# A change to a kernel

A Trainium2 kernel in raw Bass. Each change is traced through the code before it is run; then its result is given, and at the end why.

## The inputs

From the reference program:

~~~python
kernel_name = 'mk_decoder_preln_d2_seqx_r8_2ca469'
~~~

The reference program's inputs, by name, type and shape:

~~~text
x: float32 [8, 256, 256]
ctx_2048: float32 [8, 64, 256]
mask_BxSx4224_bf0: bool [8, 256, 528]
L0_attn_wq: float32 [256, 256]
L0_attn_bq: float32 [256]
L0_attn_wk: float32 [256, 256]
L0_attn_bk: float32 [256]
L0_attn_wv: float32 [256, 256]
L0_attn_bv: float32 [256]
L0_attn_wo: float32 [256, 256]
L0_attn_bo: float32 [256]
L0_xattn_wq: float32 [256, 256]
L0_xattn_wk: float32 [256, 256]
L0_xattn_wv: float32 [256, 256]
L0_xattn_wo: float32 [256, 256]
L0_ffn_router_weight: float32 [8, 256]
L0_ffn_w_in: float32 [8, 1024, 256]
L0_ffn_w_out: float32 [8, 256, 512]
L0_ffn_bias: float32 [256]
L1_attn_Wq: float32 [16, 256, 16]
L1_attn_bq: float32 [16, 16]
L1_attn_Wk: float32 [4, 256, 16]
L1_attn_bk: float32 [4, 16]
L1_attn_Wv: float32 [4, 256, 16]
L1_attn_bv: float32 [4, 16]
L1_xattn_Wq: float32 [256, 256]
L1_xattn_bq: float32 [256]
L1_xattn_Wkv: float32 [256, 512]
L1_xattn_bkv: float32 [512]
L1_xattn_Wp: float32 [256, 256]
L1_xattn_bp: float32 [256]
L1_ffn_w_router: float32 [256, 16]
L1_ffn_we1: float32 [16, 256, 128]
L1_ffn_we3: float32 [16, 256, 128]
L1_ffn_we2: float32 [16, 128, 256]
L1_ffn_ws1: float32 [256, 512]
L1_ffn_ws3: float32 [256, 512]
L1_ffn_ws2: float32 [512, 256]
~~~

## The kernel

This version passes the check below. Parts that the changes do not touch are left out, as marked.

~~~python
from contextlib import ExitStack
import numpy as np
import concourse.bass as bass
from concourse import mybir
F32 = mybir.dt.float32
BF = mybir.dt.bfloat16
I32 = mybir.dt.int32
ALU = mybir.AluOpType
ACT = mybir.ActivationFunctionType
AX = mybir.AxisListType.X
MAGIC = 12582912.0
BIG = 3.0e38
LN255 = float(np.log(255.0))
B, S, D, H, T = 8, 256, 256, 16, 16
class Signals:
# ... lines 16 to 20 left out
    def up(self, kind, *ix, by=1):
        if kind not in self.sem:
            self.sem[kind] = self.ctx.enter_context(self.nc.semaphore("s_" + kind))
# ... lines 24 to 30 left out
        return self.sem[kind], by
    def landing(self, kind, *ix):
        return self.up(kind, *ix, by=16)
    def at(self, kind, *ix):
        if any(type(i) is int and i < 0 for i in ix):
            return None
        if not self.building:
            return None
        return kind, self.value[(kind, *ix)]
class Queue:
    def __init__(self, e, sig, own):
        self.e, self.sig, self.seen, self.own, self.n = e, sig, {}, own, 0
    def wait_ge(self, *events):
        for ev in events:
            if ev is None:
                continue
            kind, v = ev
            if self.seen.get(kind, 0) < v:
                self.seen[kind] = v
                self.e.wait_ge(self.sig.sem[kind], v)
    def step(self):
        self.n += 1
        return self.sig.up(self.own, self.n)
    def chain(self):
        return self.sig.at(self.own, self.n) if self.n else None
class Tally:
# ... lines 57 to 60 left out
    iota = dma_start = indirect_dma_start = then_inc = wait_ge = same
    def value_load(self, *a, **k):
        return 0
class Banks:
    def __init__(self, sig):
        self.sig, self.of = sig, {}
# ... lines 67 to 73 left out
        before, self.until[b] = self.until[b], until
        self.of[key] = b
# ... lines 76 to 93 left out
def decoder(nc, I, out):
    with ExitStack() as ctx:
        sig = Signals(nc, ctx)
        up, landing, at = sig.up, sig.landing, sig.at
        banks = Banks(sig)
        def sb(name, shape, dt=F32):
            return ctx.enter_context(nc.sbuf_tensor(name, shape, dt))
        PS = [ctx.enter_context(nc.psum_tensor(f"ps{i}", [128, 512], F32)) for i in range(8)]
        PB = [p[:, :].bitcast(BF) for p in PS]
        x = sb("x", [128, T, D])
        xnT = sb("xnT", [128, 2, T * 128])
        xn = sb("xn", [128, 2, D])
# ... lines 106 to 118 left out
        W = sb("W", [128, 24576])
        ctxT = sb("ctxT", [128, 2, 512])
        ctxNw = sb("ctxN", [128, 8 * D])
        ctxV, ctxQ = ctxNw[:, 0:1024].rearrange("p (c d) -> p c d", c=4), halves(ctxNw[:, 1024:2048])
        work = sb("work", [128, 9700])
        SM = sb("SM", [128, 5392])
        RS = 2048 + 128
        XW = D + 8
        XS = [nc.dram_tensor("xs_scratch0", (8 * RS + 128, D), F32, kind="Internal").ap(),
              nc.dram_tensor("xs_scratch1", (16 * RS + 128, XW), F32, kind="Internal").ap()]
        YS = [nc.dram_tensor("ys_scratch0", (39 * 128, D), F32, kind="Internal").ap(),
              nc.dram_tensor("ys_scratch1", (512 + 4 * S * B, D), F32, kind="Internal").ap()]
        small = Work(SM, 0, 5136)
        w_att = [halves(small(1536)), halves(W[:, 18464:19232])]
        b_qk = [small(4), W[:, 19232:19235]]
        b_v = [small(256), W[:, 19235:19299]]
        w_o0, b_o0 = halves(small(512)), small(256)
        w_xa, w_r0, b_m0 = halves(small(2048)), halves(small(16)), small(256)
        w_kq, w_vo = w_xa[:, :, 256:512], w_xa[:, :, 512:768]
# ... lines 138 to 144 left out
        zt256, sloti = SM[:, 5136:5392], work[:, 9364:9365].bitcast(I32)
        xall = [work[:, 5604:9700].rearrange("p (t n) -> p t n", t=T), W[:, 19616:19616 + T * XW].rearrange("p (t n) -> p t n", t=T)]
        zt1 = W[:, 19616 + T * XW:19616 + (T + 1) * XW]
        yt = [W[:, 19616 + 4 * D * i:19616 + 4 * D * i + 4 * D] for i in range(4)]
        ext_i, seq_i, seq = aux[:, 0:64].bitcast(I32), aux[:, 64:144].bitcast(I32), aux[:, 144:224]
        Lg = [work[:, 5476:5604].rearrange("p (t n) -> p t n", t=T), ctxNw[:, 1608:1864].rearrange("p (t n) -> p t n", t=T)]
        kM = SM[:, 0:4096].bitcast(BF).rearrange("p (h n) -> p h n", h=H)
        Vq = ctxNw[:, 1024:1536].bitcast(BF).rearrange("p (c n) -> p c n", c=4)
        sv = ctxNw[:, 1536:1540]
        def rows_of(name):
            return I[name].rearrange("(k p) n -> p k n", p=128)
        def spread(name):
            v = I[name]
            return bass.AP(v.tensor, v.offset, [[0, 128]] + [list(p) for p in v.ap])
        def pair_mms(q, out_, pairs, start=True):
            n = len(pairs)
            for i, (l, r) in enumerate(pairs):
                mm = q.e.matmul(out_, l, r, start=start and i == 0, stop=i == n - 1, skip_group_check=True)
            return mm
        def x_ready(s, t):
            return [at("x" if t < 2 else "x1" if t < 8 else "x2", 0) if s == 0 else None,
                    at("x_a0", t) if s == 1 else None, at("x_c0", t) if s == 2 else None,
                    at("x_e", 0, t, 1) if s == 3 else None, at("x_a1", t) if s == 4 else None,
# ... lines 168 to 170 left out
        def normed(s, t):
            return xall[0 if s == 2 else 1][:, t, 0:D] if s in (2, 5) else xn[:, t % 2, :]
# ... lines 173 to 184 left out
        def ln_norm1(q, s, t, base=()):
# ... lines 186 to 188 left out
            q.wait_ge(at("rstd", s, t), at("ve", s, t), *base)
            q.e.tensor_scalar(normed(s, t), x[:, t, :], mv[:, t, 0:1], rstd[:, t:t + 1],
                              ALU.subtract, ALU.mult).then_inc(*up("xn", s, t))
# ... lines 192 to 197 left out
        def ln_norm(q, s, p, base=()):
            for t in (2 * p, 2 * p + 1):
                ln_norm1(q, s, t, base)
        def ln_turn(q, s, p, ring):
# ... lines 202 to 206 left out
            for j in (0, 1):
                q.wait_ge(at("xn", s, 2 * p + j))
# ... lines 209 to 217 left out
        def router_mms(q, L, p, ring):
            NE, w = (8, w_r0) if L == 0 else (16, w_r1)
            b, free = banks.take(ring, ("lg", L, p), [("lgs", L, p)])
            q.wait_ge(at("xnT", 2 if L == 0 else 5, p), at("w_xa", "r") if L == 0 else at("w_m1r", "r"), *free)
            for j in (0, 1):
                mm = pair_mms(q, PS[b][:, NE * j:NE * j + NE], [(xnt(2 * p + j)[k], w[:, k, :]) for k in range(2)])
            mm.then_inc(*up("lg", L, p))
        def router_copy(q, L, p):
            NE = 8 if L == 0 else 16
            q.wait_ge(at("lg", L, p), *ends(1 if L == 0 else 4))
            q.e.copy(Lg[L][:, 2 * p:2 * p + 2, :], PS[banks.of["lg", L, p]][:, 0:2 * NE].rearrange("p (j e) -> p j e", j=2)).then_inc(
                *up("lgs", L, p))
        def ends(s):
# ... lines 231 to 237 left out
            if s == 3:
                return [at("down", 0, 38), at("u_t", 0, 38), at("up", 0, 38), at("x_t", 0, 38), at("x_b0", T - 1)] + y_stored(0)
            if s == 4:
                return [at("x_a1", T - 1), at("f1t", 1, B - 1, 1), at("ps2", 1, B - 1, 3, 2), at("pv", 1, B - 1, 3)]
# ... lines 242 to 248 stand in the diff
                if next(g[0], "end") == "end":
                    g.pop(0)
                n -= 1
        class Attention:
            def __init__(self, L):
# ... lines 254 to 270 left out
                self.rf = [aux[:, 512 * w:512 * w + 256 * m] for w, m in enumerate(self.MT)]
# ... lines 272 to 282 left out
                self.DQ = nc.dram_tensor(f"q_parts{L}", (2, 3, 128, 512), BF, kind="Internal").ap()
                self.DK = nc.dram_tensor(f"k_parts{L}", (2, 3, self.KR, 512 if L == 0 else 256), BF, kind="Internal").ap()
                self.rp, self.rs, self.r2, self.ro = (0, 1, 6), (2, 3), (4, 5), (7,)
                self.ln = 0 if L == 0 else 3
                self.base = lambda: ends(0 if L == 0 else 3)
# ... lines 288 to 290 left out
            def kinds(self, g, kind):
                return ([4 * g + 2 * kind, 4 * g + 2 * kind + 1], 256, 0) if kind < 2 else ([4 * g + i for i in range(4)], 128, 1)
            def pt(self, b, g, kind):
                return self.PT[(12 * b + 3 * g + kind) % 6]
            def beside(self, i, u, kv):
                if u >= 3 and i >= 0:
                    steps(kv)
# ... lines 298 to 316 left out
            def pe_scores(self, q, b, u):
# ... lines 318 to 320 left out
                q.wait_ge(at("stack", L, b, 5), at("rows", L, 2), at("consts", "all"), *free)
# ... lines 322 to 335 left out
            def pe_attend_s(self, q, b, g, kind):
# ... lines 337 to 344 left out
                q.e.matmul(ov[:, :, 0:128], idb[:, :], bc(maskK[:, :], 1, len(hs)), start=False, stop=True,
                           skip_group_check=True).then_inc(*up("ps2", L, b, g, kind))
# ... lines 347 to 379 left out
            def tensor(self, q):
                L, rp = self.L, self.rp
                kv = [kv_tensor(q, rp) if L == 1 else mix_tensor(q, rp)]
# ... lines 383 to 441 left out
            def dve_max(self, q, b, u):
                L = self.L
                j, h0, n, w = self.group(u)
                q.wait_ge(at("s1", L, b, u), *self.base())
# ... lines 446 to 457 left out
            def dve_fin1(self, q, b, j):
                L, e = self.L, q.e
                ov = heads(PS[banks.of["f1t", L, b, j]][:, :], 32)
                q.wait_ge(at("f1t", L, b, j), *self.base())
# ... lines 462 to 468 left out
            def vector(self, q):
# ... lines 470 to 476 left out
                q.wait_ge(*self.base())
# ... lines 478 to 519 left out
            def act_hi(self, q, b, w):
                L, P = self.L, self.MP[w]
                q.wait_ge(at("qk", L, b, w), at("wr", L, b - 1, 1), *self.w_in(), *self.base())
# ... lines 523 to 532 left out
            def act_mT(self, q, b):
                L = self.L
                q.wait_ge(at("fold", L, b), at("mrow", L, b - 1, 2), *self.base())
                q.e.copy(self.mT[0:48, :], PB[banks.of["fold", L, b]][0:48, 0:256]).then_inc(*up("mT", L, b))
            def act_exp(self, q, b, g, kind):
                L, n = self.L, 4 * b + g - 2
                q.wait_ge(at("ps2", L, b, g, kind), at("pv", L, n // 4, n % 4), *self.base())
                q.e.activation(self.pt(b, g, kind), PS[banks.of["ps2", L, b, g, kind]][:, :], ACT.Exp, scale=0.25).then_inc(
                    *up("exp", L, b, g, kind))
            def act_out(self, q, b, g):
                L = self.L
                q.wait_ge(at("pv", L, b, g), at("f1t", L, b - 1, 1), *self.base())
# ... lines 545 to 576 left out
            def pool_fin1(self, q, b, j):
                if self.L == 1:
                    t = 2 * b + j
                    q.wait_ge(at("On", 1, b, j), at("x_e", 0, t, 1), at("xn", 3, t))
                    q.e.tensor_tensor(x[:, t, :], x[:, t, :], self.On[j], ALU.add).then_inc(*up("x_a1", t))
            def pool_fin2(self, q, b, j):
                t = 2 * b + j
                q.wait_ge(*x_ready(0, t), at("w_o0", "b"), at("xn", 0, t))
                q.e.tensor_tensor(x[:, t, :], x[:, t, :], b_o0, ALU.add).then_inc(*up("xa0", t))
            def gpsimd(self, q):
# ... lines 587 to 594 left out
                q.wait_ge(*self.base())
# ... lines 596 to 614 left out
            def sp_rows(self, q):
                for i in range(3):
                    if self.L == 0:
                        q.e.dma_start(self.qw[i][96:102, :], I["c_rows"][0:6, :]).then_inc(*landing("rows", 0, 2 * i - 6))
                        q.e.dma_start(self.kw[i][96:105, :], I["c_rows"][6:15, :]).then_inc(*landing("rows", 0, i))
                    else:
                        q.e.dma_start(self.kw[i][96:99, :], I["c_rows"][12:15, 0:512]).then_inc(*landing("rows", 1, i))
            def sp_stack(self, q, b):
# ... lines 623 to 625 left out
                for c, made in enumerate(("hi", "mid", "lo")):
                    q.wait_ge(at(made, L, b, 0), at(made, L, b, 1))
                    q.e.dma_start(DQ[c], self.part[0][c]).then_inc(*landing("wr", L, b, c - 4))
                    q.e.dma_start(DK[c], self.part[1][c][0:self.MP[1], :]).then_inc(*landing("wr", L, b, c - 1))
                def rows(D, c, n):
# ... lines 631 to 633 left out
                for k, (slot, c) in enumerate(((0, 0), (1, 0), (2, 0), (3, 1), (4, 1), (5, 2))):
                    q.e.dma_start(ks[16 * slot:16 * slot + 16, :, :], rows(DK, c, 1)).then_inc(*landing("stack", L, b, k - 9))
                for k, (slot, n) in enumerate(((0, 3), (3, 2), (5, 1))):
                    q.e.dma_start(qs[16 * slot:16 * slot + 16 * n, :, :], rows(DQ, 0, n)).then_inc(*landing("stack", L, b, 3 + k))
            def sp_max(self, q, b):
                L, qs, NA = self.L, self.qs[b % 3], self.NA
                q.wait_ge(at("mT", L, b))
                for c in range(3):
                    q.e.dma_start(qs[NA + c:NA + c + 1, :, :], self.mT[16 * c:16 * c + 16, :]).then_inc(*landing("mrow", L, b, c))
# ... lines 643 to 689 left out
        class Cross0:
# ... lines 691 to 759 left out
            def vector(self, q):
# ... lines 761 to 765 left out
                experts[0].dve_rank_init(q)
                self.dve_front(q, 0)
                for b in range(B):
# ... lines 769 to 789 left out
                    if b > 1:
                        steps([experts[0].dve_rank_a(q, b - 2)], 99)
                    for j in range(2):
                        t, bk, o = 2 * b + j, banks.of["c0pv", b], 8 * j + 16 * (b % 2)
                        q.wait_ge(at("c0_pv", b), at("xn", 1, t), done)
                        e.scalar_tensor_tensor(out=x[:, t, :], in0=PS[bk][:, 256 * j:256 * j + 256], scalar=sm[:, o + 3:o + 4],
                                               in1=x[:, t, :], op0=ALU.mult, op1=ALU.add).then_inc(*up("x_c0", t))
                    if b > 1:
                        steps([experts[0].dve_rank_b(q, b - 2)], 99)
                steps([experts[0].dve_rank_a(q, B - 2)], 99)
                steps([experts[0].dve_rank_b(q, B - 2)], 99)
# ... lines 801 to 822 left out
            def gpsimd(self, q):
                self.pool_front(q, 0)
                for b in range(B):
                    if b:
                        ln_pow(q, 2, b - 1)
                    if b + 2 < B:
                        ln_pow(q, 1, b + 2)
                    if b + 1 < B:
# ... lines 831 to 844 stand in the diff
                    return w(T * n, dt).rearrange("p (t e) -> p t e", e=n)
                self.Sel, self.Ia, self.v8, self.w8, self.rep = te(wr), te(wr), te(wr, 8), te(wr, 8), te(wr, 8)
                self.selb = wr(T * NE // 2, BF).rearrange("p (t e) -> p t e", e=NE)
                self.cb = wr((T + 1) * NE // 2, BF).rearrange("p (t e) -> p t e", e=NE)
                self.base1 = wr(NE)
                self.idx = te(wr, K).bitcast(I32)
                self.G, self.Ib = te(wk), te(wk)
                self.s1 = wk(2 * T).rearrange("p (a t) -> p a t", a=2)
                if L == 0:
                    self.gk = ctxNw[:, 1544:1576].rearrange("p (t e) -> p t e", e=K)
                    self.idy = ctxNw[:, 1576:1608].rearrange("p (t e) -> p t e", e=K).bitcast(I32)
                else:
                    self.gk = te(wk, K)
                self.ce, self.cf, self.endt, self.shift = [wk(NE) for _ in range(4)]
                self.col, self.offrow = wk(2), wk(256)[0:1, :].bitcast(I32)
                self.tails = wk(NE)[0:1, :].bitcast(I32)
                self.offs, self.rows = self.offrow[:, 0:128], self.offrow[:, 128:256]
                self.XB = [wk(256 if L == 0 else XW) for _ in range(self.NX)]
                self.XT = [halves(wk(256)) for _ in range(2)]
                self.cmp = wk(NE)
                if L == 0:
                    self.YG = [SM[:, 4096 + 256 * i:4352 + 256 * i] for i in range(4)] + [ctxNw[:, 256 * i:256 * i + 256] for i in range(4)]
# ... lines 867 to 869 left out
                self.UT = [wk(HD) for _ in range(2)]
                self.YB = [wk(256) for _ in range(self.NY)]
                if L == 1:
# ... lines 873 to 879 stand in the diff
                self.ra, self.rt, self.ro = (0,), (5,), (6, 7)
                self.rsh, self.rso = (1, 2, 3, 4), (5, 6, 7)
                self.row_max = NE * RS
                self.ln = 2 if L == 0 else 5
                self.base = lambda: ends(2 if L == 0 else 5)
                self.w_in = lambda: [at("w_m0", "d")] if L == 0 else [at("w_m1", "1")]
            def pe_slots(self, q):
                L, NT, NC, HD = self.L, self.NT, self.NC, self.HD
                regs = {}
                for i in range(NT + 3):
                    if i < NT:
                        s = i
                        bk, free = banks.take(self.ra, ("x_t", L, s), [("xT", L, s)])
                        q.wait_ge(at(f"ld{s % self.NX}", L, s), *free)
                        for k in range(2):
                            mm = q.e.transpose(PS[bk][:, 128 * k:128 * k + 128], self.XB[s % self.NX][:, 128 * k:128 * k + 128], idf[:, :])
                        mm.then_inc(*up("x_t", L, s))
                    if 1 <= i <= NT:
# ... lines 898 to 905 left out
                        q.wait_ge(at("xT", L, s), at("plan", L, "offs"), *self.w_in())
                        regs[s] = q.e.value_load(self.offs[0:1, s:s + 1], min_val=0, max_val=7168 if L == 0 else 3840)
                        for c in range(n):
                            for k in range(2):
                                mm = q.e.matmul(PS[bks[c]][:, 0:N], self.XT[s % 2][:, k, :],
                                                w[:, k, bass.ds(regs[s] + 512 * c if c else regs[s], N)],
                                                start=k == 0, stop=k == 1, skip_group_check=True)
                        mm.then_inc(*up("up", L, s))
                    if 2 <= i <= NT + 1:
# ... lines 915 to 920 left out
                    if i >= 3:
# ... lines 922 to 925 left out
                        for c in range(NC):
                            mm = q.e.matmul(PS[bk][:, 0:256], self.UT[s % 2][:, 128 * c:128 * c + 128],
                                            w[:, bass.ds(regs[s] + 256 * c if c else regs[s], 256)],
# ... lines 929 to 932 left out
            def pe_rank(self, q, p, ring):
                L, NE = self.L, self.NE
                b, free = banks.take(ring, ("rank", L, p), [("rank_d", L, p)])
                q.wait_ge(at("sel", L, p), at("consts", "all"), *free)
                q.e.matmul(PS[b][:, 0:2 * NE], upb[:, :], self.selb[:, 2 * p:2 * p + 2, :].rearrange("p t e -> p (t e)"),
                           start=True, stop=False, skip_group_check=True)
                q.e.matmul(PS[b][:, 0:2 * NE], oneb[:, :], self.cb[:, 2 * p:2 * p + 2, :].rearrange("p t e -> p (t e)"),
# ... lines 940 to 946 stand in the diff
                router_mms(q, L, B - 1, self.rl)
                steps(shared, 2)
                self.pe_rank(q, B - 1, self.rl)
                b, free = banks.take(self.rl, ("tot", L), [("plan", L, "tot_d")])
                q.wait_ge(*free)
                q.e.matmul(PS[b][:, 0:NE], oneb[:, :], self.cb[:, T, :], start=True, stop=True).then_inc(*up("tot", L))
                steps(shared)
                b, free = banks.take(self.rl, ("row", L), [("plan", L, "offs")])
                q.wait_ge(at("plan", L, "col"), *free)
# ... lines 956 to 962 stand in the diff
                    ba, fa = banks.take(self.rsh, ("sh_a", blk, c), [("sh_s", blk, c)])
                    q.wait_ge(at("xnT", 5, 2 * blk), at("xnT", 5, 2 * blk + 1), *self.w_in(), *fa)
                    pair_mms(q, PS[ba][:, :], [(ws13[:, k, 128 * c:128 * c + 128], xs[k]) for k in range(2)]).then_inc(*up("sh_a", blk, c))
                    yield
                    bb, fb = banks.take(self.rsh, ("sh_b", blk, c), [("sh_m", blk, c)])
                    q.wait_ge(*fb)
                    pair_mms(q, PS[bb][:, :], [(ws13[:, k, 512 + 128 * c:640 + 128 * c], xs[k]) for k in range(2)]).then_inc(*up("sh_b", blk, c))
                    yield
                for i in range(4):
                    bk, free = banks.take(self.rso, ("sh_o", 4 * blk + i), [("x_s", 4 * blk + i)])
                    q.wait_ge(at("sh_m", blk, 3), *free)
                    mm = pair_mms(q, PS[bk][:, 0:256], [(self.sU[c][:, 128 * i:128 * i + 128], ws2[:, c, :]) for c in range(4)])
                    mm.then_inc(*up("sh_o", 4 * blk + i))
                    yield
            def tensor(self, q):
# ... lines 978 to 985 stand in the diff
                for i in range(self.NE):
                    e.memset(self.base1[:, i:i + 1], float(RS * i + 1)).then_inc(*q.step())
                e.memset(self.cb[:, 0, :], 0.0).then_inc(*q.step())
                e.memset(self.rep, BIG).then_inc(*up("rep", L))
            def dve_rank_a(self, q, p):
                L, e, K, Sel, v8, rep, lg = self.L, q.e, self.K, self.Sel, self.v8, self.rep, Lg[self.L]
# ... lines 992 to 996 left out
                e.tensor_copy(rep[:, ts, 0:K], v8[:, ts, 0:K]).then_inc(*q.step())
# ... lines 998 to 1011 left out
            def dve_rank_b(self, q, p):
# ... lines 1013 to 1015 left out
                e.tensor_tensor(Ia[:, ts, :], PS[banks.of["rank", L, p]][:, 0:2 * self.NE].rearrange("p (t e) -> p t e", t=2),
# ... lines 1017 to 1026 left out
                if L == 0:
                    e.tensor_scalar(self.idx[:, ts, :], w8[:, ts, 0:self.K], -1.0, None, ALU.add).then_inc(*up("idx", L, p))
                    return
                e.tensor_scalar(self.idx[:, ts, :], w8[:, ts, 0:self.K], -1.0, None, ALU.add).then_inc(*q.step())
                e.tensor_scalar(self.El, w8[:, ts, 0:self.K], 1.0 / RS, -0.5 - 0.5 / RS, ALU.mult, ALU.add).then_inc(*q.step())
                yield
                q.wait_ge(q.chain(), at("c1_z", 1))
                e.tensor_scalar(xall[1][:, ts, D:D + 4], self.El, MAGIC, MAGIC, ALU.add, ALU.subtract).then_inc(*up("idx", L, p))
            def dve_route(self, q):
                L, e, NE, K, NT = self.L, q.e, self.NE, self.K, self.NT
                G, Sel, Ia, Ib, v8, w8, lg = self.G, self.Sel, self.Ia, self.Ib, self.v8, self.w8, Lg[L]
                def do(inst):
                    inst.then_inc(*q.step())
# ... lines 1040 to 1046 stand in the diff
                steps([self.dve_rank_b(q, B - 1)], 99)
                ce, cf, endt = self.ce, self.cf, self.endt
                q.wait_ge(at("tot", L), *self.base())
                e.scalar_tensor_tensor(out=self.tails, in0=PS[banks.of["tot", L]][0:1, 0:NE], scalar=-1.0, in1=self.base1[0:1, :],
                                       op0=ALU.add, op1=ALU.add).then_inc(*up("plan", L, "tails"))
                e.tensor_scalar(ce, PS[banks.of["tot", L]][:, 0:NE], 1.0 / 128.0, 127.0 / 128.0 - 0.5 + 1.0 / 512.0, ALU.mult, ALU.add).then_inc(
                    *up("plan", L, "tot_d"))
                q.wait_ge(at("plan", L, "tot_d"))
# ... lines 1055 to 1057 left out
                while s < NE:
                    e.tensor_tensor(ot[:, s:NE], cu[:, s:NE], cu[:, 0:NE - s], ALU.add).then_inc(*q.step())
# ... lines 1060 to 1068 left out
                e.tensor_scalar(col[:, 0:1], col[:, 0:1], NE - 1.0, 1024.0 if L == 0 else 256.0, ALU.min, ALU.mult).then_inc(*q.step())
                do(e.tensor_scalar(ce, ce, -128.0, float(RS), ALU.mult, ALU.add))
                do(e.tensor_tensor(cv, cv, ce, ALU.mult))
                do(e.tensor_reduce(col[:, 1:2], cv, AX, ALU.add))
                e.scalar_tensor_tensor(out=col[:, 1:2], in0=slotc[:, :], scalar=128.0, in1=col[:, 1:2], op0=ALU.mult, op1=ALU.add).then_inc(
                    *up("plan", L, "col"))
                steps(shared)
                q.wait_ge(at("row", L))
                e.tensor_scalar(self.offrow, PS[banks.of["row", L]][0:1, 0:256], float(NE * RS), None, ALU.min).then_inc(*up("plan", L, "offs"))
                steps(shared)
                if L == 1:
                    do(e.tensor_tensor(self.cmpt, bc(cu, 1, NT), bc(seq[:, 0:NT], 2, NE), ALU.is_le))
# ... lines 1081 to 1093 stand in the diff
                L, e, NE, K = self.L, q.e, self.NE, self.K
                G, Sel, Ia, Ib, v8, w8, lg = self.G, self.Sel, self.Ia, self.Ib, self.v8, self.w8, Lg[L]
                e.tensor_tensor(lg, lg, v8[:, :, 0:1].to_broadcast([128, T, NE]), ALU.subtract).then_inc(*up("lg_d", L))
                yield
# ... lines 1098 to 1108 left out
                e.scalar_tensor_tensor(out=G, in0=G, scalar=1.0 if L == 0 else 0.8, in1=bc(self.s1[:, 1, :], 2, NE),
                                       op0=ALU.mult, op1=ALU.mult).then_inc(*q.step())
                yield
                for j in range(K):
                    q.wait_ge(q.chain())
                    e.tensor_tensor(Ib, Ia, w8[:, :, j:j + 1].to_broadcast([128, T, NE]), ALU.is_equal).then_inc(*q.step())
# ... lines 1115 to 1133 left out
                        yield
                q.wait_ge(q.chain())
                e.tensor_scalar(self.idy, w8[:, :, 0:K], -1.0, None, ALU.add).then_inc(*up("idy", L))
            def dve_slots(self, q):
# ... lines 1138 to 1156 stand in the diff
                if self.y_by(s) == by:
                    q.wait_ge(at("down", L, s), at(f"{stored[L]}{i}", s - self.NY), *self.base())
                    copy(self.YB[i], PS[banks.of["down", L, s]][:, 0:256]).then_inc(*up(by, L, s))
            def dve_shared(self, q, blk):
                for c in range(4):
                    q.wait_ge(at("sh_s", blk, c), at("sh_b", blk, c), at("sh_o", 4 * blk - 1), *self.base())
                    q.e.tensor_tensor(self.sU[c], self.sS[c % 2], PS[banks.of["sh_b", blk, c]][:, :], ALU.mult).then_inc(*up("sh_m", blk, c))
# ... lines 1164 to 1176 stand in the diff
                                             in1=x[:, t, :], op0=ALU.mult, op1=ALU.add).then_inc(*up("x_e", L, t, j))
            def vector(self, q):
# ... lines 1179 to 1200 stand in the diff
                        q.e.activation(Lg[L], Lg[L], ACT.Exp).then_inc(*up("lg_e", L))
                    if i < NT:
                        s = i
                        q.wait_ge(at("x_t", L, s), at("up", L, s - 2), *self.base())
                        q.e.copy(self.XT[s % 2], halves(PS[banks.of["x_t", L, s]][:, 0:256])).then_inc(*up("xT", L, s))
                    if 1 <= i <= NT:
                        s = i - 1
                        q.wait_ge(at("up", L, s), at("u_t", L, s - 2), *self.base())
                        q.e.activation(self.Ub[s % 2], PS[banks.of["up", L, s, 0]][:, 0:HD], ACT.Silu).then_inc(*up("silu", L, s))
# ... lines 1210 to 1217 stand in the diff
                    q.e.activation(self.sS[c % 2], PS[banks.of["sh_a", blk, c]][:, :], ACT.Silu).then_inc(*up("sh_s", blk, c))
                    yield
            def pool_scatter(self, q, p):
                L, K = self.L, self.K
                for t in (2 * p, 2 * p + 1):
                    for j in range(K):
                        q.wait_ge(at("idx", L, p), at("xn", self.ln, t))
                        q.e.indirect_dma_start(XS[L], bass.IndirectOffsetOnAxis(ap=self.idx[:, t, j:j + 1], axis=0),
                                               xall[L][:, t, :], None).then_inc(*landing("sc", L, t, j))
# ... lines 1227 to 1232 stand in the diff
                if L == 0:
                    q.wait_ge(*self.base())
                    q.e.memset(kM, 0.0).then_inc(*up("kM0"))
                    for t in range(T):
                        q.wait_ge(at("x_c0", t), at("w_xa", "r"), at("xn", 2, t))
                        q.e.tensor_tensor(x[:, t, :], x[:, t, :], b_m0, ALU.add).then_inc(*up("x_b0", t))
                else:
                    for n in range(self.NT):
                        q.wait_ge(at("y_d", L, n), at("place", L, n, 1))
                        q.e.indirect_dma_start(YS[1], bass.IndirectOffsetOnAxis(ap=self.dst[n % self.NY], axis=0),
                                               self.YB[n % self.NY], None).then_inc(*landing(f"su{n % self.NY}", n))
            def fetch(self, q, t):
                L, K = self.L, self.K
                q.wait_ge(*y_stored(L), at("sc", L, T - 1, K - 1), at("idy", L), at("x_b0", T - 1))
                q.wait_ge(at("x_e", L, t - 4, K - 1))
# ... lines 1248 to 1265 stand in the diff
                    if i + NX - 1 < NT:
                        load(i + NX - 1)
                    if i >= 3 and L == 0:
                        s = i - 3
                        q.wait_ge(at(self.y_by(s), L, s))
                        q.e.dma_start(YS[0][128 * s:128 * s + 128, :], self.YB[s % NY]).then_inc(*landing(f"st{s % NY}", s))
# ... lines 1272 to 1389 left out
        class Cross1:
# ... lines 1391 to 1515 left out
            def vector(self, q):
# ... lines 1517 to 1519 left out
                e.memset(zt1, 0.0).then_inc(*q.step())
                q.wait_ge(at("iota", 1))
                e.tensor_copy(seq, seq_i).then_inc(*q.step())
                e.tensor_copy(xall[1][:, :, D + 4:D + 8], ext_i.rearrange("p (t j) -> p t j", j=4)).then_inc(*up("c1_z", 1))
# ... lines 1524 to 1529 left out
                for i, (t, h) in enumerate(self.rounds):
# ... lines 1531 to 1539 left out
                    steps(queries)
# ... lines 1541 to 1556 left out
                    if h == 1 and self.ln5(t - 1) is not None:
                        rank.append(experts[1].dve_rank_a(q, self.ln5(t - 1)))
                    if h == 9 and self.ln5(t - 1) is not None:
                        rank.append(experts[1].dve_rank_b(q, self.ln5(t - 1)))
                    steps(rank)
# ... lines 1562 to 1572 left out
            def scalar(self, q):
                self.act_q3T(q, 0)
                for i, (t, h) in enumerate(self.rounds):
# ... lines 1576 to 1592 left out
                q.wait_ge(at("c1_mx", t, h), at("c1_sq", t), at("c1_exp", t - 1, h))
                q.e.tensor_scalar(self.nb[:, h:h + 1], self.mm[:, h:h + 1], self.nsq[t % 2][:, h:h + 1], LN255, ALU.mult, ALU.add).then_inc(
                    *up("c1_nb", t, h))
            def gpsimd(self, q):
                rows_out = []
                q.wait_ge(*ends(4))
                q.e.iota(ext_i, pattern=[[512, T], [1, 4]], base=512, channel_multiplier=4).then_inc(*q.step())
                q.e.iota(seq_i, pattern=[[1, 80]], base=0, channel_multiplier=0).then_inc(*up("iota", 1))
                self.pool_Q3(q, 0)
                for i, (t, h) in enumerate(self.rounds):
                    if 1 <= i < self.N + 1:
                        self.pool_nb(q, *self.unit(i - 1))
                    if h in (6, 7) and self.ln5(t) is not None:
                        ln_pow1(q, 5, 2 * self.ln5(t) + h - 6)
                    if h == 10 and t + 1 < T:
                        self.pool_Q3(q, t + 1)
                    if h == 11 and t < T:
                        q.wait_ge(at("x_a1", t), at("w_cr1", "bp"), at("xn", 4, t))
                        q.e.tensor_tensor(x[:, t, :], x[:, t, :], bp1, ALU.add).then_inc(*up("c1_xb", t))
                    if h in (12, 13) and self.ln4(t):
# ... lines 1613 to 1619 stand in the diff
        cross0, cross1 = Cross0(), Cross1()
        experts = [Experts(0), Experts(1)]
        def tensor_program(q):
            attention[0].tensor(q)
            cross0.tensor(q)
            experts[0].tensor(q)
            attention[1].tensor(q)
            cross1.tensor(q)
            experts[1].tensor(q)
        def vector_program(q):
# ... lines 1630 to 1638 left out
            e.memset(zt256, 0.0).then_inc(*up("consts", "z256"))
            q.wait_ge(at("iota"))
# ... lines 1641 to 1643 left out
            experts[0].vector(q)
            attention[1].vector(q)
            cross1.vector(q)
            experts[1].vector(q)
        def scalar_program(q):
            attention[0].scalar(q)
            cross0.scalar(q)
            experts[0].scalar(q)
            attention[1].scalar(q)
            cross1.scalar(q)
            experts[1].scalar(q)
        def gpsimd_program(q):
            q.e.iota(sloti, pattern=[[0, 1]], base=0, channel_multiplier=1).then_inc(*up("iota"))
            attention[0].gpsimd(q)
            cross0.gpsimd(q)
            experts[0].gpsimd(q)
            attention[1].gpsimd(q)
            cross1.gpsimd(q)
            experts[1].gpsimd(q)
        def sync_program(q):
            e = q.e
            xd, od = I["x"].rearrange("(t p) d -> p t d", p=128), out.rearrange("(t p) d -> p t d", p=128)
            def late(dst, src, *name):
                return lambda: e.dma_start(dst, src).then_inc(*landing(*name))
            e.dma_start(x[:, 0:2, :], xd[:, 0:2, :]).then_inc(*landing("x", 0))
            e.dma_start(W[:, 0:512], I["c_sq"]).then_inc(*landing("c", "sq"))
            e.dma_start(w_att[0], rows_of("w_att0")).then_inc(*landing("w_att", 0))
            e.dma_start(b_qk[0], I["b_qk0"]).then_inc(*landing("w_att", "qk"))
            e.dma_start(b_v[0], spread("b_v0")).then_inc(*landing("w_att", "b"))
            attention[0].sp_rows(q)
            e.dma_start(x[:, 2:8, :], xd[:, 2:8, :]).then_inc(*landing("x1", 0))
# ... lines 1675 to 1677 left out
            attention[0].sync(q, [
# ... lines 1679 to 1683 left out
                [late(XS[0][8 * RS:8 * RS + 128, :], zt256, "dummy", 0)],
                *[[w] for w in win]])
            q.wait_ge(*ends(1))
            e.dma_start(win0[:, 1, 4096:8192], win_d[:, 1, 4096:8192]).then_inc(*landing("w_m0", "c"))
            e.dma_start(wout0.rearrange("p (c n) -> p c n", c=32), I["w_out0"].rearrange("(c p) n -> p c n", p=128)).then_inc(*landing("w_m0", "d"))
            experts[0].sync(q)
            q.wait_ge(at("down", 0, 38))
            e.dma_start(w_att[1], rows_of("w_att1")).then_inc(*landing("w_at1", "w"))
            e.dma_start(b_qk[1], I["b_qk1"]).then_inc(*landing("w_at1", "qk"))
            e.dma_start(b_v[1], spread("b_v1")).then_inc(*landing("w_at1", "b"))
            attention[1].sp_rows(q)
            e.dma_start(wq1, rows_of("w_q1")).then_inc(*landing("w_cr1", "q"))
            e.dma_start(wkv, rows_of("w_kv1")).then_inc(*landing("w_cr1", "kv"))
            e.dma_start(wp1, rows_of("w_p1")).then_inc(*landing("w_cr1", "p"))
            e.dma_start(bq1, spread("b_q1")).then_inc(*landing("w_cr1", "bq"))
            e.dma_start(bkv, spread("b_kv1")).then_inc(*landing("w_cr1", "bkv"))
            e.dma_start(bp1, spread("b_p1")).then_inc(*landing("w_cr1", "bp"))
# ... lines 1701 to 1706 left out
            e.dma_start(we13, rows_of("we13")).then_inc(*landing("w_m1", "1"))
            q.wait_ge(at("c1_z", 1))
            e.dma_start(XS[1][16 * RS:16 * RS + 128, :], zt1).then_inc(*landing("dummy", 1))
            experts[1].sync(q)
            q.wait_ge(*y_stored(1), at("dummy", 1))
            for t in range(T + 4):
                q.wait_ge(at("x_e", 1, t - 4, 3))
                if t < T:
# ... lines 1715 to 1720 stand in the diff
        for name, program in programs.items():
            program(Queue(Tally(), sig, name))
        sig.build()
        banks.restart()
# ... lines 1725 to 1731 left out
def constants():
    i = np.arange(128)
    sq = np.zeros((128, 512), np.float32)
# ... lines 1735 to 1748 left out
    pos = np.arange(S, dtype=np.float32)
    rows = np.ones((15, H, S), np.float32)
    rows[3:6] = pos
    for c in range(3):
        rows[6 + c] = part(slopes[:, None] * pos[None, :])[c]
        rows[9 + c] = -part(slopes)[c][:, None]
    bits = (rows.reshape(15, H * S // 2, 2).view(np.uint32) >> 16).astype(np.uint32)
    return {"c_sq": sq, "c_rows": (bits[:, :, 0] | (bits[:, :, 1] << 16)).view(np.float32)}
_OUT = ((2048, 256), "float32")
def layout(inp):
# ... lines 1759 to 1762 left out
    order = np.arange(256).reshape(8, 2, 16).transpose(1, 2, 0).reshape(256)
# ... lines 1764 to 1777 left out
    m["b_qk1"] = c(cat([a["L1_attn_bq"].reshape(-1)[order], a["L1_attn_bk"].reshape(-1)[order1], np.zeros(64, np.float32)]).reshape(3, 128).T)
# ... lines 1779 to 1793 left out
    I = {k: nc.dram_tensor(f"in_{k}", v.shape, mybir.dt.from_np(v.dtype), kind="ExternalInput").ap()
         for k, v in arrays.items()}
# ... lines 1796 to 1799 left out
~~~

## The check

Each version is built for the chip and then run in the instruction-level simulator with its race detector on. The run must end, and the outputs must be finite and agree with the reference within bounds. A version can fail by a data race, a semaphore race, a deadlock, NaN or inf, wrong values, a read of memory that it has not written, or a refusal by the build. The simulator fills memory that was never written with NaN and refuses most reads of bytes that still belong to an earlier tile.

## Change 1, to the kernel above

~~~diff
--- before.py
+++ after.py
@@ -242,7 +242,7 @@
             return [at("x_c1", T - 1), at("c1_s", T - 1, H - 1), at("c1_ot", T - 1), at("c1_o", T - 1)]
         stored = ("st", "su")
         def y_stored(L):
-            NT, NY = ((39, 2), (79, 4))[L]
+            NT, NY = ((39, 2), (79, 6))[L]
             return [at(f"{stored[L]}{i}", (NT - 1 - i) // NY * NY + i) for i in range(NY)]
         def steps(g, n=1):
             while n and g:
@@ -831,14 +831,14 @@
                         self.pool_front(q, b + 1)
                     if b > 1:
                         steps([experts[0].pool_scatter(q, b - 2)], 99)
-                steps([experts[0].pool_scatter(q, B - 2)], 99)
+                experts[0].rows_out = [experts[0].pool_scatter(q, B - 2)]
         class Experts:
             def __init__(self, L):
                 self.L, self.rows_out = L, []
                 self.NE, self.K, self.NT, self.NC = (8, 2, 39, 4) if L == 0 else (16, 4, 79, 1)
                 NE, K, NT = self.NE, self.K, self.NT
                 self.HD = HD = 128 * self.NC
-                self.NX, self.NY = (3, 2) if L == 0 else (4, 4)
+                self.NX, self.NY = (3, 2) if L == 0 else (4, 6)
                 wr = Work(work, *((4640, 5476) if L == 0 else (8460, 9700)))
                 wk = Work(work, 0, 4640 if L == 0 else 8460)
                 def te(w, n=NE, dt=F32):
@@ -873,7 +873,7 @@
                     self.sU = [wk(512) for _ in range(4)]
                     self.sS = [wk(512) for _ in range(2)]
                     self.El, self.own = aux[:, 224:232].rearrange("p (t e) -> p t e", t=2), aux[:, 232:312]
-                    self.cmpt = wk(NT * NE).rearrange("p (t e) -> p t e", e=NE)
+                    self.cmpt = ctxNw[:, 0:NT * NE].rearrange("p (t e) -> p t e", e=NE)
                     self.dm, self.dst = [wk(5) for _ in range(self.NY)], [wk(1).bitcast(I32) for _ in range(self.NY)]
                 self.rl = (0, 1)
                 self.rh = (1, 2, 3, 4) if L == 0 else (1, 2, 3)
@@ -940,7 +940,7 @@
                            start=False, stop=True, skip_group_check=True).then_inc(*up("rank", L, p))
             def pe_route(self, q):
                 L, NE = self.L, self.NE
-                shared = [self.pe_shared(q, 0)] if L == 1 else []
+                shared = self.shared = [self.pe_shared(q, 0), self.pe_shared(q, 1)] if L == 1 else []
                 steps(shared, 4)
                 ln_turn(q, self.ln, B - 1, self.rl)
                 steps(shared)
@@ -956,7 +956,7 @@
                 for i in range(2):
                     mm = q.e.transpose(PS[b][0:1, 128 * i:128 * i + 128], self.col[:, i:i + 1], idf[:, :])
                 mm.then_inc(*up("row", L))
-                steps(shared, 99)
+                steps(shared, 9)
             def pe_shared(self, q, blk):
                 xs = [xnT[:, k, 512 * blk:512 * blk + 512] for k in range(2)]
                 for c in range(4):
@@ -978,8 +978,7 @@
                 self.pe_route(q)
                 self.pe_slots(q)
                 if self.L == 1:
-                    for blk in range(1, 4):
-                        steps([self.pe_shared(q, blk)], 99)
+                    steps(self.shared + [self.pe_shared(q, 2), self.pe_shared(q, 3)], 99)
             def dve_rank_init(self, q):
                 L, e = self.L, q.e
                 q.wait_ge(*ends(1 if L == 0 else 4))
@@ -1040,7 +1039,7 @@
                     q.wait_ge(q.chain())
                 ln_stats(q, self.ln, B - 1)
                 ln_norm(q, self.ln, B - 1, self.base())
-                shared = [self.dve_shared(q, 0)] if L == 1 else []
+                shared = [self.dve_shared(q, 0), self.dve_shared(q, 1)] if L == 1 else []
                 steps(shared)
                 steps([self.dve_rank_a(q, B - 1)], 99)
                 steps(shared)
@@ -1081,13 +1080,17 @@
                     e.tensor_reduce(self.own[:, 0:NT], self.cmpt, AX, ALU.add).then_inc(*q.step())
                     for i in range(self.NY):
                         e.tensor_scalar(self.dm[i][:, 4:5], slotc[:, :], 128.0 * i, None, ALU.add).then_inc(*q.step())
-                steps(shared, 99)
+                steps(shared, 7)
+                self.later = shared
             def dve_place(self, q, s):
                 L, i = self.L, s % self.NY
                 xb, dm = self.XB[s % self.NX], self.dm[i]
                 q.wait_ge(at(f"ld{s % self.NX}", L, s), q.chain())
                 q.e.scalar_tensor_tensor(out=dm[:, 0:4], in0=xb[:, D:D + 4], scalar=self.own[:, s:s + 1], in1=xb[:, D + 4:D + 8],
                                          op0=ALU.is_equal, op1=ALU.mult).then_inc(*up("place", L, s, 0))
+            def dve_dst(self, q, s):
+                L, i = self.L, s % self.NY
+                dm = self.dm[i]
                 q.wait_ge(at("place", L, s, 0), at(f"su{i}", s - self.NY))
                 q.e.tensor_reduce(self.dst[i], dm, AX, ALU.max).then_inc(*up("place", L, s, 1))
             def dve_gates(self, q):
@@ -1138,19 +1141,21 @@
                 L, NT, HD = self.L, self.NT, self.HD
                 gates = [self.dve_gates(q)]
                 for i in range(1, NT + 3):
-                    if L == 1 and i <= NT:
-                        self.dve_place(q, i - 1)
                     steps(gates)
                     if i <= NT:
                         s = i - 1
                         src = PS[banks.of["up", L, s, 1]][:, 0:HD] if L == 0 else PS[banks.of["up", L, s, 0]][:, HD:2 * HD]
                         q.wait_ge(at("silu", L, s))
                         q.e.tensor_tensor(self.Ub[s % 2], self.Ub[s % 2], src, ALU.mult).then_inc(*up("u", L, s))
+                        if L == 1:
+                            self.dve_place(q, s)
                     if 2 <= i <= NT + 1:
                         s = i - 2
                         q.wait_ge(at("u_t", L, s), at("down", L, s - 2), *self.base())
                         q.e.tensor_copy(self.UT[s % 2], PS[banks.of["u_t", L, s]][:, 0:HD]).then_inc(*up("uT", L, s))
                     if i >= 3:
+                        if L == 1:
+                            self.dve_dst(q, i - 3)
                         self.y_copy(q, i - 3, "y_d", q.e.tensor_copy)
             def y_copy(self, q, s, by, copy):
                 L, i = self.L, s % self.NY
@@ -1164,13 +1169,13 @@
                     yield
                 for i in range(4):
                     t = 4 * blk + i
-                    q.wait_ge(at("sh_o", t), at("xn", 5, t))
+                    q.wait_ge(at("sh_o", t), at("xn", 5, t), at("x_e", 1, t, 3) if t >= 12 else None)
                     q.e.scalar_tensor_tensor(out=x[:, t, :], in0=PS[banks.of["sh_o", t]][:, 0:256], scalar=0.2, in1=x[:, t, :],
                                              op0=ALU.mult, op1=ALU.add).then_inc(*up("x_s", t))
                     yield
             def add(self, q, t):
                 L, K = self.L, self.K
-                q.wait_ge(at(f"g{t % 4}", L, t, K - 1) if L == 0 else at(f"ld{t % 4}", 2, t), at("x_b0", t) if L == 0 else at("x_s", t))
+                q.wait_ge(at(f"g{t % 4}", L, t, K - 1) if L == 0 else at(f"ld{t % 4}", 2, t), at("x_b0", t) if L == 0 else at("x_s", t) if t < 12 else at("xn", 5, t))
                 for j in range(K):
                     q.wait_ge(q.chain(), at("x_e", L, t, j - 1))
                     q.e.scalar_tensor_tensor(out=x[:, t, :], in0=self.YG[(K * t + j) % len(self.YG)], scalar=self.gk[:, t, j:j + 1],
@@ -1179,22 +1184,21 @@
                 self.dve_route(q)
                 self.dve_slots(q)
                 if self.L == 1:
-                    for blk in range(1, 4):
-                        beside = [self.dve_shared(q, blk)]
-                        steps(beside, 4)
-                        for t in range(4 * blk - 4, 4 * blk):
-                            self.add(q, t)
-                            steps(beside, 1)
-                    for t in range(12, 16):
+                    beside = self.later + [self.dve_shared(q, 2), self.dve_shared(q, 3)]
+                    for t, n in enumerate((1, 1, 2, 2, 2, 1, 1, 1, 1, 2, 2, 1, 1, 1, 2, 1)):
+                        steps(beside, n)
                         self.add(q, t)
+                    steps(beside, 99)
             def scalar(self, q):
                 L, NT, HD = self.L, self.NT, self.HD
-                shared = [self.act_shared(q, 0)] if L == 1 else []
+                shared = [self.act_shared(q, 0), self.act_shared(q, 1)] if L == 1 else []
                 steps(shared, 2)
                 ln_copy(q, self.ln, B - 1)
                 steps(shared)
                 router_copy(q, L, B - 1)
-                steps(shared, 99)
+                steps(shared)
+                self.zeros(q, "zu", 1)
+                steps(shared, 3)
                 for i in range(NT + 3):
                     if i == 2:
                         q.wait_ge(at("lg_d", L))
@@ -1210,8 +1214,7 @@
                     if i >= 3:
                         self.y_copy(q, i - 3, "y_a", q.e.copy)
                 if L == 1:
-                    for blk in range(1, 4):
-                        steps([self.act_shared(q, blk)], 99)
+                    steps(shared + [self.act_shared(q, 2), self.act_shared(q, 3)], 99)
             def act_shared(self, q, blk):
                 for c in range(4):
                     q.wait_ge(at("sh_a", blk, c), at("sh_m", blk, c - 2) if c > 1 else at("sh_m", blk - 1, c + 2), *self.base())
@@ -1227,6 +1230,7 @@
                         yield
             def gpsimd(self, q):
                 L, K = self.L, self.K
+                steps(self.rows_out, self.K - 1)
                 ln_pow(q, self.ln, B - 1)
                 steps(self.rows_out, 99)
                 steps([self.pool_scatter(q, B - 1)], 99)
@@ -1248,18 +1252,20 @@
                 for j in range(K):
                     q.e.indirect_dma_start(self.YG[(K * t + j) % len(self.YG)], None, YS[0],
                                            bass.IndirectOffsetOnAxis(ap=self.idy[:, t, j:j + 1], axis=0)).then_inc(*landing(f"g{t % 4}", L, t, j))
+            def zeros(self, q, kind, first):
+                L = self.L
+                q.wait_ge(at("plan", L, "tails"), at(kind, 0, 6 + first) if L else at("dummy", 0))
+                for i in range(first, self.NE, 2):
+                    row = q.e.value_load(self.tails[0:1, i:i + 1], min_val=0, max_val=self.NE * RS - 128)
+                    q.e.dma_start(XS[L][bass.ds(row, 128), :], zt1 if L else zt256).then_inc(*landing(kind, L, i))
             def sync(self, q):
                 L, NT, NX, NY = self.L, self.NT, self.NX, self.NY
                 def load(s):
-                    q.wait_ge(at("sc", L, T - 1, self.K - 1), at("zt", L, self.NE - 1), at("plan", L, "offs"))
+                    q.wait_ge(at("sc", L, T - 1, self.K - 1), at("zt", L, self.NE - 2), at("zu", L, self.NE - 1), at("plan", L, "offs"))
                     row = q.e.value_load(self.rows[0:1, s:s + 1], min_val=0, max_val=self.row_max)
                     q.wait_ge(at("x_t", L, s - NX), at("place", L, s - NX, 0) if L else None, *self.base())
                     q.e.dma_start(self.XB[s % NX], XS[L][bass.ds(row, 128), :]).then_inc(*landing(f"ld{s % NX}", L, s))
-                q.wait_ge(at("plan", L, "tails"), at("zt", 0, 7) if L else at("dummy", 0))
-                zeros = zt1 if L else zt256
-                for i in range(self.NE):
-                    row = q.e.value_load(self.tails[0:1, i:i + 1], min_val=0, max_val=self.NE * RS - 128)
-                    q.e.dma_start(XS[L][bass.ds(row, 128), :], zeros).then_inc(*landing("zt", L, i))
+                self.zeros(q, "zt", 0)
                 for i in range(NX - 1):
                     load(i)
                 for i in range(NT + 3):
@@ -1613,7 +1619,7 @@
                         ln_pow1(q, 4, 2 * self.ln4(t) + h - 12)
                     if h == 13 and self.ln5(t - 1) is not None:
                         rows_out.append(experts[1].pool_scatter(q, self.ln5(t - 1)))
-                    if h % 2 == 0:
+                    if h % 2 == 0 and t < T:
                         steps(rows_out)
                 experts[1].rows_out = rows_out
         attention = [Attention(0), Attention(1)]
@@ -1715,6 +1721,7 @@
                     rows = YS[1][512 + 512 * t:1024 + 512 * t, :].rearrange("(p j) d -> p (j d)", j=4)
                     e.dma_start(yt[t % 4], rows).then_inc(*landing(f"ld{t % 4}", 2, t))
                 if t >= 4:
+                    q.wait_ge(at("x_s", t - 4))
                     e.dma_start(od[:, t - 4, :], x[:, t - 4, :]).then_inc(*landing("out", t - 4))
             q.wait_ge(at("out", T - 1))
         programs = {"pe": tensor_program, "dve": vector_program, "act": scalar_program, "pool": gpsimd_program, "sp": sync_program}
~~~

### Trace

1. Hunks in order.
- `y_stored`, `self.NY`: layer 1 output ring goes from 4 to 6; semaphores `su0..su5`; more `YB`, `dm`, `dst`.
- `experts[0].rows_out`: the scatter for pair 6 moves from Cross0 into `Experts.gpsimd`.
- `cmpt`: from `work` to `ctxNw[:, 0:1264]`.
- `pe_route`, `tensor`: shared block 1 joins block 0; 9 steps after the row transposes; the remainder runs after the slots.
- `dve_route`: same, with 7 steps and `self.later`.
- `dve_place` split; `dve_dst` new and later.
- `dve_shared`/`add`: for t >= 12 the order is `add` then shared.
- `vector`: step counts by tuple.
- `scalar`: `zeros` for odd experts on the ACT queue, kind `zu`.
- `gpsimd`: `steps(self.rows_out, K-1)` before `ln_pow`.
- `sync`: even zeros, waits on `zt` and `zu`.
- Cross1 `steps(rows_out)` only for t < T.
- Final output waits `x_s`.

2. Ring of 6. `YB[s % 6]` is written after `at(f"{stored[L]}{i}", s - 6)`, where the scatter of slot s-6 landed on `su{s%6}`. `y_stored(1)`: NT-1=78; i=0: 78//6*6+0=78; i=1: 77//6*6+1=73; i=5: 73//6*6+5=77. The last slots are 73..78, one per semaphore. Correct. For layer 0, `(39, 2)` is unchanged.

3. Space. `wk` for L=1 holds 8460 words. Removed: 79*16=1264. Added: 2 YB of 256=512, 2*5 + 2*1=12, total 524. The net is a decrease of 740, so the pool shrinks.

4. `cmpt` in `ctxNw[:, 0:1264]`. Who else uses `ctxNw` in layer 1 experts: `Lg[1]` is 1608:1864; `Vq` 1024:1536 and `sv` 1536:1540 belong to Cross1; `gk`/`idy` 1544:1608 and the second half of `YG` at 0:1024 are layer 0. Question: does Cross1 still read `Vq` while `cmpt` is written? The write comes after the wait on `at("row", 1)`, which follows `tot`, `rank` for pair 7 and `router_mms` for pair 7, needing `xnT` 5 of the last pair and so all of `x_c1`; `dve_route` also waits `*self.base()` = `ends(5)` before `tot`. The printed return lists `x_c1` T-1, `c1_s`, `c1_ot`, `c1_o` T-1, the last Cross1 products. `cmpt` is written and then reduced on the same DVE: `do` and chained steps, as before. Closed.

5. The split `dve_place`. First part writes `dm[i][:,0:4]` for slot s at iteration i=s+1; `dve_dst` for s runs at iteration s+3. Between them, places s+1 and s+2 write other `dm` entries of six. Place s+6 runs at iteration s+7, after `dst` s at s+3 on the same queue. WAR: `dve_place` waits `q.chain()`, which covers DVE's instructions only up to its last `q.step()`. The read by reduce s (iteration s+3) against the write s+6 (iteration s+7): the `dve_dst` reduce signals `place`, and the wait on `place(s+3,0)` in `dve_dst` of s+3 (iteration s+6) is for a later value of `place`, so it covers that reduce. Semaphore `place` values: increments now run place0(0), place0(1), place0(2), place1(0), place0(3), ... on one engine, so cumulative values rise in program order if `Signals` numbers them in build order. A wait on `place(s,0)` value in `dve_dst` is not already passed in `seen`, since these values rise with s; fine. `dst(s)` waits `place(s,0)`, earlier in order. At i=3: place(2) then dst(0) waits place(0,0). Closed.

6. `dst` rewritten at s against `su{i}` s-6: waited. Pool reads `dst` after `place(n,1)` and `y_d(n)`. `dm[4:5]` set in `dve_route` for all NY with `q.step()`; the chain wait in `dve_place` covers it.

7. Deadlock in `load` and place. `load(s)` waits `place(s-4,0)` and `x_t(s-4)`. `place(s-4,0)` now runs after the `u` multiply of s-4, which needs `silu(s-4)`, `up(s-4)`, `xT(s-4)`, `plan offs`. PE order: at trip i, transpose s=i waits `ld(i)`, then up(i-1). load(4) wants place(0), whose DVE turn is i=1: needs up(0), which PE issues at trip 1 after transpose 1 only. PE trip 4 transposes 4 needing load(4) needing place(0): done by trip 1 of PE plus ACT and DVE trip 1. At DVE trip 3, `u(2)`, place(2), `uT(1)`, dst(0), y_copy(0): down(0) is PE trip 3. load(6) needs place(2). No cycle. `dve_dst` waits `su(s-6)`: pool, which needs y_d(s-6). Closed.

8. `zeros` on ACT. `scalar` calls `self.zeros(q, "zu", 1)` for both layers. It waits `at("plan", L, "tails")` and, for L=1, `at("zu", 0, 7)`; for L=0, `dummy`. On SP `first=0`: `at("zt", 0, 6)`. Loop `range(first, 8, 2)`: odd 1,3,5,7 on ACT; 0,2,4,6 on SP. Existing keys match. For L=1 NE=16: last even 14=NE-2, last odd 15. `load` waits both. Semaphore race question: does wait for `zu` 15 with four or eight DMAs in flight hold? It is the total count, so all have landed. For the other layer's increments, `at(kind, 0, 6+first)` orders the layers. `tails` is read by ACT value_load; `tails` is written by DVE before `plan tails`. `tails` lies in `wk`, not reused within the experts' phase.

9. Zero blocks against scatter rows. The tails rows are from count+RS*i for 128 rows: past the expert's own rows, so disjoint from scattered rows; 128 rows fit within RS=2176. Layer 1 source `zt1` is `W` at 19616+16*264=23840..24104, memset by Cross1 DVE; `plan tails` follows it on DVE. `yt` covers 19616:23712, away from `zt1`. ACT waits `plan tails`, which is a DVE increment after the memset on the same queue. For `dummy` 1, SP wrote XS[1] elsewhere. Different rows.

10. ACT deadlock in the `zeros` wait: ACT in `scalar` first does shared 2, ln_copy, shared 1, router_copy, shared 1, then waits `tails`. `tails` needs `tot` on PE, which needs cb from dve_rank_a(7), rank(7), lg(7), lgs from `router_copy`. For L=1, count ACT shared steps done before: 2+1+1=4, silus of block 0 c=0..3. Silu c=2 needs `sh_m(0,0)`, c=3 needs `sh_m(0,1)`. DVE performs `steps(shared)` after `ln_norm` (sh_m 0), then after rank_a (sh_m 1). `rank_a` needs lgs, before ACT's fourth. DVE sh_m 1 needs sh_s(0,1), done in the first two. ACT's c=2 (third step, before router_copy) needs sh_m(0,0): DVE does it after ln_norm, no ACT router_copy needed. c=3, after router_copy, needs sh_m(0,1): DVE after rank_a. Then DVE rank_b, tot, tails. Closed so far.

11. After that: DVE `steps(shared)` two more between `col` and `offs`: sh_m 2 and 3, then steps(shared, 7). Block 0 has 8 steps (4 muls, 4 adds), so 4 adds plus sh_m(1,0), (1,1), (1,2). ACT `steps(shared, 3)` gives silus (1,0), (1,1), (1,2); (1,2) needs sh_m(1,0). DVE's (1,2) needs sh_s(1,2): done. PE count: block 0 has 8 + 4 =12 yields. Steps: 4, 1, (one more between printed lines: unseen lines 940 region shows `steps(shared)` then `steps(shared, 2)`), 1, 9: 4+1+2+1+9=17. So block 0's 12 and 5 of block 1: a0,b0,a1,b1,a2. `next` ending costs a count: `steps` on an ended generator pops and then does `n -= 1`, so the exhaustion takes a step.

12. Effect of that cost. `if next(g[0],"end")=="end": g.pop(0)` then `n -= 1`. So the transition from block 0 to block 1 spends one. PE: 17 - 12 - 1 = 4 of block 1: a0,b0,a1,b1. ACT: 2+1+1+3=7: block 0's 4 yields, 1 for the end, 2 of block 1: silus (1,0),(1,1). DVE: 1+1+1+1+7=11 if every call is printed: 8 of block 0, 1 end, 2 of block 1: sh_m (1,0),(1,1). All three agree on two chunks: c=0 and 1 of block 1. This corrects step 11: PE has four half-steps, which serve exactly DVE's two muls. No queue waits for a chunk deferred on another.

13. Banks across the slot phase. `sh_a`/`sh_b` of block 1 use `rsh` 1..4, freed by sh_s/sh_m of c=0,1, which the engines do before their slots; the slot ring waits through `free`. The `sS`, `sU` buffers persist in `wk` and belong to nothing else. DVE's sh_m(1,0) waits `sh_o(3)`, PE done in block 0. The rest after the slots starts with c=2: ACT waits sh_m(1,0), done.

14. Tail. `vector`: `beside` begins with block 1 having muls 2,3 left, then x_s 4..7, end, block 2, block 3. Trip counts cumulative at t: 1,2,4,6,8,9,10,11,12,14,16,17,18,19,21,22. `add(t)` for t<12 waits `x_s(t)`; is it issued beforehand? t=0..3: block 0 done. Block 1: steps 1,2 = muls, 3..6 = x_s 4..7; before add(4) 8 steps, past 6. Step 7 = end, 8..11 = block 2 muls, 12..15 = x_s 8..11: before add(8) cumulative 12 gives x_s 8; add(9) 14 gives x_s 9,10; add(10) 16 has x_s 11. Step 16 = end, 17..20 = block 3 muls, 21..24 = x_s 12..15. Before add(12): 18, mul 2; before add(14): 21 reaches x_s 12, which waits x_e(12,3): add(12) was issued at t=12. Before add(15): 22 = x_s 13, needs x_e(13): done. The final 99 does 14, 15. `steps(beside,99)` fine.

15. `x_e` and `x_s` values in waits: x_s t>=12 waits x_e(1,t,3), so read-modify is ordered. `add` for t>=12 waits `xn` 5 t rather than x_s. The output loop waits x_e(t-4,3) and x_s(t-4): both needed, both present. yt reload t waits x_e(t-4). Semaphore order of `x_e` and `x_s` is DVE program order.

16. Pool. `experts[0].rows_out` has one generator for pair 6. `steps(rows_out, K-1)` = 1 for L=0, then ln_pow(2, 7), then the rest. Line 1227's yield granularity is partly hidden; a yield follows each DMA or tile. The scatter waits `idx(0,6)`, from dve_rank_b(6) in Cross0 vector, before any wait on ln_pow(2,7). No cycle: rank_b(6) needs Cross0 work only. But `cross0` previously finished the scatter before Experts gpsimd; before the slots ACT and others do not depend on it, and SP's `load` waits `sc`. For L=1, `rows_out` was handed over, 3 steps then ln_pow(5,7): pair 6's `idx` from Cross1 `rank_b`, issued at h=9 of a later round. Rank for pair 6 occurs before the vector program ends Cross1; pending pieces in left-out lines. `steps` on an empty list is a no-op.

17. Weighing. The riskiest new access is `cmpt` over `Vq`'s columns, closed by `q.wait_ge(at("tot", L), *self.base())`; next the odd zero DMAs, closed by `load` waiting both `zt` and `zu`. No fault was found; what stays hidden is the semaphore list and line 1227's yields. The forecast is a pass.

Verdict before the run: it passes the check (chance of passing: 80 in 100).

### Result

The version failed with a data race.

~~~text
RaceCondition: Single-core race (core 0)
WRITE(ys_scratch1) without proper synchronization with prior op WRITE(ys_scratch1) that updates s_su0 to 16, but this WRITE only waited on s_su0 >= 0. Both are SDMA packets (numbered per (queue, engine) ring, over the whole run, in the order their producers registered them): prior is packet #128 on SWDGE queue 0 (qPoolDynamic) engine 3; current is packet #133 on SWDGE queue 0 (qPoolDynamic) engine 1: different SDMA engines of one queue, and nothing but a waited semaphore orders packets across engines. Remedy: wait the earlier DMA's semaphore before issuing the later one, or keep every packet o [cut]
Prior Instruction I-23077 :  PL DMACopy out=[dt.float32@ys_scratch1_set:[[256, 8704], [1, 256]]] in=[dt.float32@work_set+3042:[[9700, 128], [1, 256]], dt.int32@work_set+7680:[[9700, 128], [1, 1]], R[Pool_last_index_23075]] queue=qPoolDynamic mode=Copy oob_is_err=True cce_op=AluOpType.bypass single_packet=False ant_dge_precooked=False  update:S[s_su0]+=16
Current Instruction I-23102 :  PL DMACopy out=[dt.float32@ys_scratch1_set:[[256, 8704], [1, 256]]] in=[dt.float32@work_set+4322:[[9700, 128], [1, 256]], dt.int32@work_set+7685:[[9700, 128], [1, 1]], R[Pool_last_index_23100]] queue=qPoolDynamic mode=Copy oob_is_err=True cce_op=AluOpType.bypass single_packet=False ant_dge_precooked=False  update:S[s_su5]+=16
~~~

## Trying a fix

The message sets the prior scatter, on `su0` from `YB[0]` and `dst[0]`, against the current one on `su5`; the current DMA has no satisfied wait for `su0`. Their output rows overlap in `ys_scratch1`. Column 4 of `dm[i]` is `slotc` (likely the partition p) plus 128 * i, the spill row of a padding row. `NY = 6` extends spills to 767, yet the iota puts real rows from 512. Spill rows of `i = 5` are 640 to 767, all real rows of tile 0; `i = 4` covers 512 to 639. `ALU.max` can also replace a small real row by a larger spill row. A repair that keeps the ring of six can give six disjoint spill blocks below every real row. Folding the spills into four blocks would leave slots s and s+4 unordered, so the base, allocation and final reads move to 768 together.

~~~diff
--- before.py
+++ after.py
@@ -128,5 +128,5 @@
               nc.dram_tensor("xs_scratch1", (16 * RS + 128, XW), F32, kind="Internal").ap()]
         YS = [nc.dram_tensor("ys_scratch0", (39 * 128, D), F32, kind="Internal").ap(),
-              nc.dram_tensor("ys_scratch1", (512 + 4 * S * B, D), F32, kind="Internal").ap()]
+              nc.dram_tensor("ys_scratch1", (768 + 4 * S * B, D), F32, kind="Internal").ap()]
         small = Work(SM, 0, 5136)
         w_att = [halves(small(1536)), halves(W[:, 18464:19232])]
@@ -1603,5 +1603,5 @@
                 rows_out = []
                 q.wait_ge(*ends(4))
-                q.e.iota(ext_i, pattern=[[512, T], [1, 4]], base=512, channel_multiplier=4).then_inc(*q.step())
+                q.e.iota(ext_i, pattern=[[512, T], [1, 4]], base=768, channel_multiplier=4).then_inc(*q.step())
                 q.e.iota(seq_i, pattern=[[1, 80]], base=0, channel_multiplier=0).then_inc(*up("iota", 1))
                 self.pool_Q3(q, 0)
@@ -1719,5 +1719,5 @@
                 q.wait_ge(at("x_e", 1, t - 4, 3))
                 if t < T:
-                    rows = YS[1][512 + 512 * t:1024 + 512 * t, :].rearrange("(p j) d -> p (j d)", j=4)
+                    rows = YS[1][768 + 512 * t:1280 + 512 * t, :].rearrange("(p j) d -> p (j d)", j=4)
                     e.dma_start(yt[t % 4], rows).then_inc(*landing(f"ld{t % 4}", 2, t))
                 if t >= 4:
~~~

Spills occupy 0 to 767 and real rows 768 to 8959, so different ring entries no longer share a row, and the maximum always picks a real row when one exists. Reuse of one spill block is six slots apart and `dve_dst` waits for that scatter. The final read ends at 1280 + 512 * 15 = 8960, the new height. The remaining risk is a later fault in the moved shared steps or a left-out use of base 512. Chance of passing: 88 in 100.

The patched version passed the check.

The run confirms that moving the base, the tensor height and the final reads to 768 removes the reported race; the patched version was not run on a chip. It cures the fault: six spill blocks end at row 767, below every real row. The ring of six stays whole, no wait is added, and 256 more rows of `ys_scratch1` are spent. The three lines were tested only together. That `slotc` holds the partition number remains a guess at left-out lines.

## Why change 1 failed

In this kernel the dump row made from a ring index must stay below the first real row, because `ALU.max` chooses between the two. Before the change, `NY` = 4 put the dump rows at 0 to 511, exactly under `base=512`, and the waits on `su0` to `su3` ordered each reuse of a dump block.

On a chip the fault would do harm. The Trainium skill's DMA page says that nothing orders DMAs across the engines. Even in order, a dump could overwrite a real row, and the maximum could misdirect one (not run).

The trace in hindsight. Step 6 went wrong. It took up "`dm[4:5]` set in `dve_route` for all NY with `q.step()`" and closed on ordering, without working out the values written. Step 2 checked the ring of 6 only for its semaphores. The printed `slotc[:, :], 128.0 * i` reaches 128*5+127 = 767 at `i` = 5 if `slotc` runs to 127, and the printed `base=512` lies below that. That sum would have shown the overlap before the run.

Step 11's remark about unseen lines is also wrong: `steps(shared)` and `steps(shared, 2)` are printed. Its sum of 17 holds, but its counts for block 1 leave out the step that the end of block 0 takes, as step 12 says: two chunks are reached, not three. Step 11 also puts two DVE `steps(shared)` calls between `col` and `offs`; in the printed code the second comes after `offs`. Steps 16 and 17 call the yield of line 1227 hidden, but the diff prints it at the indentation of the body of the loop over `j`, so one yield follows each DMA. Step 12's counts and step 14's cumulative counts recount correctly. Step 17 named `cmpt` as the riskiest access, which was not where the fault lay.

To carry over. When a change enlarges a ring whose index also forms a row number, as in `128.0 * i`, compute the largest row and compare it with the base where real data begins.
